# A change to a kernel

A Trainium2 kernel in Tile for eight cores. Each change is traced through the code before it is run; then its result is given, and at the end why.

## The inputs

From the reference program:

~~~python
kernel_name = 'mk_recurrent_d1_jaxref_r8_50cd53'
~~~

The reference program's inputs, by name, type and shape, before any split over the cores:

~~~text
L0_attn_hidden_states: bfloat16 [8, 512, 128]
L0_attn_Wq: bfloat16 [256, 128]
L0_attn_bq: bfloat16 [256]
L0_attn_Wk: bfloat16 [256, 128]
L0_attn_bk: bfloat16 [256]
L0_attn_Wv: bfloat16 [256, 128]
L0_attn_bv: bfloat16 [256]
L0_attn_Wo: bfloat16 [128, 256]
L0_attn_bo: bfloat16 [128]
L0_ffn_wq: bfloat16 [128, 128]
L0_ffn_wk: bfloat16 [128, 128]
L0_ffn_wv: bfloat16 [128, 128]
L0_ffn_wp: bfloat16 [128, 128]
L0_ffn_wo: bfloat16 [128, 128]
L0_ffn_ln1_g: bfloat16 [128]
L0_ffn_ln1_b: bfloat16 [128]
L0_ffn_ln2_g: bfloat16 [128]
L0_ffn_ln2_b: bfloat16 [128]
L0_ffn_sel_w: bfloat16 [128, 32]
L0_ffn_keys: bfloat16 [32, 128, 128]
L0_ffn_values: bfloat16 [32, 128, 128]
~~~

## The kernel

This version passes the check below.

~~~python
import numpy as np
import concourse.bass as bass
import concourse.tile as tile
from concourse import mybir
F32 = mybir.dt.float32
F16 = mybir.dt.float16
BF16 = mybir.dt.bfloat16
ALU = mybir.AluOpType
AF = mybir.ActivationFunctionType
AX = mybir.AxisListType
S, D, H, E = 512, 128, 16, 32
NF = 59
NKEEP = 54
R_Q = 2 * NF
R_M = R_Q + 8
NPE = 12
SHIFT = 70.0
R_OK = 1e33
def input_shard_spec():
    return {"L0_attn_hidden_states": (("core_a", "core_b", "hbm"), None, None)}
def _tables():
    f = 1.0 / 10000.0 ** (np.arange(0, D, 2, dtype=np.float64) / D)
    low = f[NKEEP:]
    n = NF - NKEEP
    lo2, hi2 = low[-1] ** 2, low[0] ** 2
    th = np.cos((2 * np.arange(n) + 1) * np.pi / (2 * n))
    nodes2 = (lo2 + hi2) / 2 + (hi2 - lo2) / 2 * th
    nodes = np.sqrt(nodes2)
    L = np.ones((n, len(low)))
    for a in range(n):
        for c in range(n):
            if c != a:
                L[a] *= (low**2 - nodes2[c]) / (nodes2[a] - nodes2[c])
    fr = np.concatenate([f[:NKEEP], nodes])
    csin = np.zeros((NF, 64))
    ccos = np.zeros((NF, 64))
    csin[:NKEEP, :NKEEP] = ccos[:NKEEP, :NKEEP] = np.eye(NKEEP)
    ccos[NKEEP:, NKEEP:] = L
    csin[NKEEP:, NKEEP:] = L * low[None, :] / nodes[:, None]
    mg = np.zeros((128, 2, 128))
    mg[:64, 0, :NF] = csin.T
    mg[64:, 0, NF:R_Q] = ccos.T
    mg[64:, 1, :NF] = ccos.T
    mg[:64, 1, NF:R_Q] = -csin.T
    ident_q = np.zeros((128, 2, 128))
    for g in range(4):
        for d in range(8):
            ident_q[32 * g + d, 0, R_Q + d] = 1.0
    tok = (4 * np.arange(128)[None, :] + np.arange(4)[:, None]).reshape(-1)
    ang = fr[:, None] * tok[None, :]
    phi = np.zeros((128, S))
    phi[:NF], phi[NF:R_Q] = np.sin(ang), np.cos(ang)
    phi[R_M] = 1.0
    rc = np.zeros((128, S))
    rs = np.zeros((128, S))
    rc[:NF] = rc[NF:R_Q] = np.cos(ang)
    rs[:NF] = rs[NF:R_Q] = np.sin(ang)
    rc[R_Q : R_Q + 8] = 1.0
    rot = np.concatenate([np.stack([rc[:, 256 * h : 256 * h + 256], rs[:, 256 * h : 256 * h + 256]], 1) for h in (0, 1)], 1)
    return mg, ident_q, phi, rot
def kernel(tc, ins, outs):
    nc = tc.nc
    out = outs[0]
    mg, ident_q, phi, rot_np = _tables()
    mgf = mg.reshape(128, 256)
    mg_hi = mgf.astype(np.float16)
    mg_lo = (mgf - mg_hi.astype(np.float64)).astype(np.float16)
    c_16 = nc.inline_tensor(
        np.concatenate([np.eye(128), mg_hi, mg_lo, ident_q.reshape(128, 256)], axis=1).astype(np.float16), name="c_16"
    )
    c_id32 = nc.inline_tensor(np.eye(128).astype(np.float32), name="c_id32")
    c_rot = nc.inline_tensor(rot_np.astype(np.float32).reshape(128, 1024), name="c_rot")
    sel = np.zeros((E, NPE, 128), np.float16)
    sel[np.arange(NPE), np.arange(NPE)] = 1.0
    c_sel = nc.inline_tensor(sel.reshape(E, NPE * 128), name="c_sel")
    c_phi = nc.inline_tensor(phi.astype(np.float16), name="c_phi")
    A = lambda n: ins["L0_attn_" + n]
    W = lambda n: ins["L0_ffn_" + n]
    v, s, g, t = nc.vector, nc.scalar, nc.gpsimd, nc.tensor
    sc8 = float(1.0 / np.sqrt(8.0))
    sc128 = float(1.0 / np.sqrt(128.0))
    with (
        tc.sbuf_pool(name="const", bufs=1) as cp,
        tc.sbuf_pool(name="work", bufs=3) as wk,
        tc.sbuf_pool(name="pbuf", bufs=4) as pb,
        tc.sbuf_pool(name="fallback", bufs=1) as fb,
        tc.psum_pool(name="ps_a", bufs=2) as psa,
        tc.psum_pool(name="ps_st", bufs=2) as pst,
        tc.psum_pool(name="ps_m", bufs=1) as psm,
        tc.psum_pool(name="ps_s", bufs=1) as pss,
        tc.manual_schedule(engines={mybir.EngineType.PE, mybir.EngineType.DVE, mybir.EngineType.Activation, mybir.EngineType.Pool}),
    ):
        s.preload_act_table_set("natural_log_exp_and_others")
        x = cp.tile([128, 4, 128], BF16, name="x")
        nc.sync.dma_start(out=x[:], in_=A("hidden_states").rearrange("o (p f) d -> p (o f) d", f=4))
        wraw = {n: cp.tile([128, 128], BF16, name="raw_" + n) for n in ("wq", "wk", "wp", "wv", "wo")}
        s.dma_start(out=wraw["wp"][:], in_=W("wp")[:, :])
        c16 = cp.tile([128, 896], F16, name="c16")
        s.dma_start(out=c16[:], in_=c_16[:, :])
        id16 = c16[:, 0:128]
        for n in ("wk", "wq"):
            s.dma_start(out=wraw[n][:], in_=W(n)[:, :])
        vecs = cp.tile([128, 4], BF16, name="vecs")
        ld = nc.sync.dma_start
        for k, n in enumerate(("ln1_g", "ln1_b")):
            ld(out=vecs[:, k : k + 1], in_=W(n).rearrange("(p o) -> p o", o=1))
        id32t = cp.tile([128, 128], F32, name="id32")
        id32 = id32t[:]
        ld(out=id32, in_=c_id32[:, :])
        kst = [cp.tile([128, 4, S], F16, name=f"kst{q}") for q in range(4)]
        aw = cp.tile([128, 3, 2, 128], BF16, name="aw")
        for k, n in enumerate(("Wq", "Wk")):
            ld(out=aw[:, k], in_=A(n).rearrange("(h p) d -> p h d", h=2))
        abq = cp.tile([128, 2, 2], BF16, name="abq")
        ld(out=abq[:, 0, :], in_=A("bq").rearrange("(h p) -> p h", h=2))
        ld(out=kst[0][:], in_=c_phi[:, :].unsqueeze(1).to_broadcast([128, 4, S]))
        rot = cp.tile([128, 2, 2, 256], F32, name="rot")
        rv = c_rot[:, :].rearrange("p (h a b) -> p h a b", h=2, a=2)
        ld(out=rot[:, 0], in_=rv[:, 0])
        ld(out=wraw["wv"][:], in_=W("wv")[:, :])
        ld(out=aw[:, 2], in_=A("Wv").rearrange("(h p) d -> p h d", h=2))
        awo = cp.tile([128, 2, 128], BF16, name="awo")
        ld(out=awo[:], in_=A("Wo").rearrange("d (h e) -> d h e", h=2))
        ld(out=abq[:, 1, :], in_=A("bv").rearrange("(h p) -> p h", h=2))
        abo = cp.tile([1, 128], BF16, name="abo")
        ld(out=abo[:], in_=A("bo").rearrange("(o d) -> o d", o=1))
        epst = cp.tile([128, 2], F32, name="epst")
        v.memset(epst[:, 0:1], 1e-5)
        v.memset(epst[:, 1:2], 1e-10)
        mhalf = cp.tile([128, 2], F32, name="mhalf")
        g.memset(mhalf[:], -0.5)
        wpsp = cp.tile([128, 4, 4, 32], BF16, name="wpsp")
        v.memset(wpsp[:], 0.0)
        wsp = cp.tile([128, 4, 4, 32], F16, name="wsp")
        g.memset(wsp[:], 0.0)
        ones = cp.tile([1, 128], BF16, name="ones")
        g.memset(ones[:], 1.0)
        vaug = cp.tile([128, 4, H, 9], F16, name="vaug")
        g.memset(vaug[:], 1.0)
        w16 = cp.tile([128, 3, 128], F16, name="w16")
        idb = cp.tile([128, 128], BF16, name="idb")
        vecf = cp.tile([128, 4], F32, name="vecf")
        g.tensor_copy(wpsp[:, :, :, 0:8], wraw["wp"][:].rearrange("p (t g d) -> p t g d", t=4, g=4))
        g.tensor_copy(w16[:, 0, :], wraw["wk"][:])
        g.tensor_copy(wsp[:, :, :, 0:8], wraw["wq"][:].rearrange("p (t g d) -> p t g d", t=4, g=4))
        g.tensor_copy(idb[:], id16)
        dummy = cp.tile([128, 512], BF16, name="dummy")
        v.memset(dummy[:], 0.0)
        idle_ps = pst.tile([128, 512], F32, name="idle_ps", tag="st")
        def warm(k):
            for _ in range(k):
                t.matmul(idle_ps[:], dummy[:, 0:128], dummy[:], start=True, stop=True)
        warm(9)
        st6 = wk.tile([128, 4, 6], F32, name="st6")
        mv = cp.tile([128, 4, 2], F32, name="mv")
        for b in range(4):
            v.bn_stats(st6[:, b, :], x[:, b, :])
        for b in range(4):
            v.bn_aggr(mv[:, b, :], st6[:, b, :])
        r12 = cp.tile([128, 2, 4], F32, name="r12")
        for k in (1, 0):
            s.activation(r12[:, k, :], mv[:, :, 1], AF.Ln, bias=epst[:, k : k + 1], scale=(1.0, 1.0 + 1e-5)[k])
            s.activation(r12[:, k, :], r12[:, k, :], AF.Exp, scale=-0.5)
        wg = cp.tile([128, 4, 256], F16, name="wg")
        wgm = cp.tile([128, 4, 4, 256], F16, name="wgm")
        v.memset(wgm[:, 0:2], 0.0)
        g.memset(wgm[:, 2:4], 0.0)
        def build_wg(q, copy):
            ps = pss.tile([128, 256], F32, name="wg_ps", tag="s")
            w = wpsp[:, q].rearrange("p g d -> p (g d)")
            t.matmul(ps[:], id16, c16[:, 640:896], start=True, stop=False)
            t.matmul(ps[:], w, c16[:, 128:384], start=False, stop=False)
            t.matmul(ps[:], w, c16[:, 384:640], start=False, stop=True)
            copy(wg[:, q], ps[:])
            for j in range(4):
                rows = slice(32 * j, 32 * j + 8)
                v.tensor_copy(wgm[rows, q, j, :], wg[rows, q, :])
        z = cp.tile([128, 4, 128], F32, name="z")
        xn16 = cp.tile([128, 4, 128], F16, name="xn16")
        nmr = cp.tile([128, 4], F32, name="nmr")
        v.tensor_copy(vecf[:, 0:2], vecs[:, 0:2])
        x1h = cp.tile([128, S], F16, name="x1h")
        x1f = cp.tile([128, S], F32, name="x1f")
        x1l = cp.tile([128, S], F16, name="x1l")
        halves = (slice(0, 256), slice(256, 512))
        zts = [psm.tile([128, 256], F32, name="zt_a", tag="m"), psa.tile([128, 256], F32, name="zt_b", tag="a")]
        v.scalar_tensor_tensor(nmr[:], mv[:, :, 0], -1.0, r12[:, 0, :], op0=ALU.mult, op1=ALU.mult)
        for b in range(4):
            v.tensor_scalar(z[:, b, :], x[:, b, :], mv[:, b, 0:1], r12[:, 1, b : b + 1], op0=ALU.subtract, op1=ALU.mult)
            t.transpose(zts[b // 2][:, 128 * (b % 2) : 128 * (b % 2) + 128], z[:, b, :], id32)
        for c, zt in zip(halves, zts):
            s.activation(x1h[:, c], zt[:], AF.Identity, scale=vecf[:, 0:1], bias=vecf[:, 1:2])
        for c, zt in zip(halves, zts):
            v.tensor_scalar(x1f[:, c], zt[:], vecf[:, 0:1], vecf[:, 1:2], op0=ALU.mult, op1=ALU.add)
        for c in halves:
            v.tensor_sub(x1l[:, c], x1f[:, c], x1h[:, c])
        build_wg(0, s.copy)
        warm(3)
        def xn16_block(b):
            s.activation(xn16[:, b, :], x[:, b, :], AF.Identity, scale=r12[:, 0, b : b + 1], bias=nmr[:, b : b + 1])
        kt = cp.tile([128, S], F16, name="kt")
        qt = [cp.tile([128, S], F16, name=f"qt{q}") for q in range(4)]
        selw = cp.tile([128, E], BF16, name="selw")
        sel16 = cp.tile([128, E], F16, name="sel16")
        ktd = nc.dram_tensor("ktd", [128, S], F16, kind="Internal")
        def k_rows(q):
            if q == 0:
                for j in range(4):
                    ld(out=kst[q][R_Q : R_Q + 8, j, :], in_=kt[8 * j : 8 * j + 8, :])
                ld(out=ktd[:, :], in_=kt[:])
            else:
                ld(out=kst[q][R_Q : R_Q + 8, :, :], in_=ktd[32 * q : 32 * q + 32, :].rearrange("(j d) c -> d j c", d=8))
        def q_proj(q, c, eng, pool=pst, tag="st"):
            ps = pool.tile([128, c.stop - c.start], F32, name="q_ps", tag=tag)
            w = wsp[:, q].rearrange("p g d -> p (g d)")
            t.matmul(ps[:], w, x1h[:, c], start=True, stop=False)
            t.matmul(ps[:], w, x1l[:, c], start=False, stop=True)
            if eng is s:
                s.activation(qt[q][:, c], ps[:], AF.Copy)
            else:
                v.tensor_copy(qt[q][:, c], ps[:])
        q_proj(0, halves[0], v, psm, "m")
        kt_ps = pst.tile([128, S], F32, name="kt_ps", tag="st")
        t.matmul(kt_ps[:], w16[:, 0, :], x1h[:], start=True, stop=False)
        t.matmul(kt_ps[:], w16[:, 0, :], x1l[:], start=False, stop=True)
        for b in range(4):
            xn16_block(b)
        s.activation(kt[:], kt_ps[:], AF.Copy)
        ld(out=kst[1][:], in_=c_phi[:, :].unsqueeze(1).to_broadcast([128, 4, S]))
        k_rows(0)
        for q in (2, 3):
            ld(out=kst[q][:], in_=c_phi[:, :].unsqueeze(1).to_broadcast([128, 4, S]))
        k_rows(1)
        def late_loads():
            for q in (2, 3):
                k_rows(q)
            ld(out=rot[:, 1], in_=rv[:, 1])
            for k, n in enumerate(("ln2_g", "ln2_b")):
                ld(out=vecs[:, 2 + k : 3 + k], in_=W(n).rearrange("(p o) -> p o", o=1))
            ld(out=selw[:], in_=W("sel_w")[:, :])
            ld(out=wraw["wo"][:], in_=W("wo")[:, :])
        acc = cp.tile([128, 4, H, 8], F16, name="acc")
        pvs = cp.tile([128, 2, 4, 2, 4, 9], F32, name="pvs")
        U = [cp.tile([128, 2, 4, 256], F16, name=f"U{q}") for q in range(4)]
        xn = cp.tile([128, 4, 128], F32, name="xn")
        unit = lambda n: (n // 16, n % 16 // 4, n % 4)
        PT, NEGM, SS = {}, {}, {}
        small = None
        def build_u(n):
            hf, q, j0 = unit(n)
            cols = slice(256 * hf, 256 * hf + 256)
            gps = [psa.tile([128, 2, 256], F32, name="g_ps", tag="a") for _ in range(2)]
            for k in range(2):
                for a in range(2):
                    t.matmul(
                        gps[k][:, a, :], wgm[:, q, j0 + k, 128 * a : 128 * (a + 1)], qt[q][:, cols], start=True, stop=True,
                    )
            for k in range(2):
                cs = wk.tile([128, 2, 256], F32, name="cs")
                v.tensor_mul(cs[:], gps[k][:], rot[:, hf])
                g.tensor_add(U[q][:, hf, j0 + k, :], cs[:, 0, :], cs[:, 1, :])
        def sample(n):
            hf, q, _ = unit(n)
            SS[n // 4] = ps = psa.tile([128, 8, 64], F32, name="ss_ps", tag="a")
            NEGM[n // 4] = wk.tile([128, 8], F32, name="negm")
            for k in range(8):
                j, b = k // 2, k % 2
                t.matmul(
                    ps[:, k, :], U[q][0:R_M, hf, j, 128 * b : 128 * (b + 1)], kst[q][0:R_M, j, 0:128:2],
                    start=True, stop=True,
                )
            v.tensor_reduce(NEGM[n // 4][:], ps[:], axis=AX.X, op=ALU.max, negate=True)
        def max_row(n):
            hf, q, _ = unit(n)
            ps = SS[n // 4][0:8, 0:2, :].rearrange("p a b -> p (a b)")
            t.transpose(ps, NEGM[n // 4][:], id32)
            mt = wk.tile([8, 128], F16, name="mt")
            v.tensor_scalar(mt[:], ps, -SHIFT / sc8, None, op0=ALU.add)
            ld(out=U[q][R_M : R_M + 1, hf].rearrange("o h (b p) -> o (h b) p", b=2), in_=mt[:])
        def scores(n):
            hf, q, j = unit(n)
            ps = pst.tile([128, 4, 256], F32, name="st_ps", tag="st")
            if 22 <= n < 31:
                t.matmul(ps[:, 0, :], dummy[:, 0:128], dummy[:, 0:256], start=True, stop=True)
            for jb in range(4):
                t.matmul(
                    ps[:, jb, :], kst[q][0 : R_M + 1, j, 128 * jb : 128 * (jb + 1)], U[q][0 : R_M + 1, hf, j, :],
                    start=True, stop=True,
                )
            PT[n] = pb.tile([128, 4, 256], BF16, name="pt")
            s.activation(PT[n][:], ps[:], AF.Exp, scale=sc8)
        def pv_of(n):
            k = 72 * (n // 4 % 2)
            return small[:, k : k + 72].rearrange("p (b h d) -> p b h d", b=2, h=4)
        def values(n):
            hf, q, j = unit(n)
            pv = pv_of(n)
            for b in range(2):
                for jb in range(4):
                    t.matmul(
                        pv[:, b, j, :], PT[n][:, jb, 128 * b : 128 * (b + 1)], vaug[:, jb, 4 * q + j, :],
                        start=jb == 0, stop=jb == 3,
                    )
        def normalize(n):
            hf, q, _ = unit(n)
            v.tensor_copy(pvs[:, hf, q].rearrange("p b h d -> p (b h d)"), pv_of(n).rearrange("p b h d -> p (b h d)"))
            rc_ = wk.tile([128, 2, 4], F32, name="rc")
            v.reciprocal(rc_[:], pvs[:, hf, q, :, :, 8])
            g.tensor_mul(
                acc[:, 2 * hf : 2 * hf + 2, 4 * q : 4 * q + 4, :], pvs[:, hf, q, :, :, 0:8],
                rc_[:].unsqueeze(3).to_broadcast([128, 2, 4, 8]),
            )
        flags = [cp.tile([1, 1], mybir.dt.int32, name=f"fl{hf}") for hf in range(2)]
        def unsafe(hf, pool, tag):
            mx = wk.tile([128, 1], F32, name="mx")
            v.tensor_reduce(mx[:], pvs[:, hf, :, :, :, 8].rearrange("p q b h -> p (q b) h"), axis=AX.XY, op=ALU.max)
            mc_ = wk.tile([128, 1], F32, name="mc_")
            v.tensor_scalar(mc_[:], mx[:], R_OK, None, op0=ALU.is_ge)
            yield
            ps = pool.tile([1, 128], F32, name="mx_ps", tag=tag)
            t.transpose(ps[:], mc_[:], id32)
            v.tensor_reduce(flags[hf][:], ps[:], axis=AX.X, op=ALU.max)
        def exact_if(hf):
            flag = nc.values_load(flags[hf][0:1, 0:1], min_val=0, max_val=1, skip_runtime_bounds_check_because="is_ge gives 0 or 1")
            with tc.If(flag > 0):
                for q in range(4):
                    with tc.For_i(0, 4, 1) as j:
                        uh = fb.tile([128, 256], F16, name="uh")
                        kh = fb.tile([128, S], F16, name="kh")
                        vh = fb.tile([128, 4, 9], F16, name="vh")
                        v.tensor_copy(uh[0:R_M], U[q][0:R_M, hf, bass.ds(j, 1), :].rearrange("p o i -> p (o i)"))
                        v.tensor_copy(kh[:], kst[q][:, bass.ds(j, 1), :].rearrange("p o i -> p (o i)"))
                        v.tensor_copy(vh[:], vaug[:, :, bass.ds(4 * q + j, 1), :].rearrange("p b o d -> p b (o d)"))
                        negm = fb.tile([128, 2], F32, name="negx")
                        for b in range(2):
                            ps = psa.tile([128, S], F32, name="sx_ps", tag="a")
                            t.matmul(ps[:], uh[0:R_M, 128 * b : 128 * (b + 1)], kh[0:R_M, :], start=True, stop=True)
                            v.tensor_reduce(negm[:, b : b + 1], ps[:], axis=AX.X, op=ALU.max, negate=True)
                        ps = psa.tile([2, 128], F32, name="mx2_ps", tag="a")
                        t.transpose(ps[:], negm[:], id32)
                        mt = fb.tile([2, 128], F16, name="mtx")
                        v.tensor_copy(mt[:], ps[:])
                        nc.sync.dma_start(out=uh[R_M : R_M + 1, :].rearrange("o (b p) -> o b p", b=2), in_=mt[:])
                        pt = fb.tile([128, 4, 256], BF16, name="ptx")
                        for c in range(2):
                            ps = psa.tile([128, 2, 256], F32, name="stx_ps", tag="a")
                            for k in range(2):
                                jb = 2 * c + k
                                t.matmul(ps[:, k, :], kh[0 : R_M + 1, 128 * jb : 128 * (jb + 1)], uh[0 : R_M + 1, :], start=True, stop=True)
                            s.activation(pt[:, 2 * c : 2 * c + 2, :], ps[:], AF.Exp, scale=sc8)
                        pv = psa.tile([128, 2, 9], F32, name="pvx", tag="a")
                        for b in range(2):
                            for jb in range(4):
                                t.matmul(pv[:, b, :], pt[:, jb, 128 * b : 128 * (b + 1)], vh[:, jb, :], start=jb == 0, stop=jb == 3)
                        rc_ = fb.tile([128, 2, 1], F32, name="rcx")
                        v.reciprocal(rc_[:], pv[:, :, 8:9])
                        ah = fb.tile([128, 2, 8], F16, name="ah")
                        v.tensor_mul(ah[:], pv[:, :, 0:8], rc_[:].to_broadcast([128, 2, 8]))
                        v.tensor_copy(acc[:, 2 * hf : 2 * hf + 2, bass.ds(4 * q + j, 1), :].rearrange("p b o d -> p b (o d)"), ah[:])
                for _ in project(hf, psa, "a", fb):
                    pass
        sout = cp.tile([128, 4, 128], F32, name="sout")
        def complex_attention():
            xt_ps = psm.tile([128, S], F16, name="xt_ps", tag="m")
            for b in range(4):
                t.transpose(xt_ps[:, 128 * b : 128 * (b + 1)], xn16[:, b, :], id16)
            xnt = cp.tile([128, S], F16, name="xnt")
            s.activation(xnt[:], xt_ps[:], AF.Copy)
            yield
            ps = psm.tile([128, 132], F32, name="mc_ps", tag="m")
            for h in range(2):
                t.matmul(ps[:, 0:128], aw[:, 0, h, :], aw[:, 1, h, :], start=h == 0, stop=h == 1)
            for h in range(2):
                t.matmul(ps[:, 128:129], aw[:, 1, h, :], abq[:, 0, h : h + 1], start=h == 0, stop=h == 1)
            mc = cp.tile([128, 128], F16, name="mc")
            s.activation(mc[:], ps[:, 0:128], AF.Copy)
            cb = cp.tile([128, 1], F32, name="cb")
            s.activation(cb[:], ps[:, 128:129], AF.Copy)
            yield
            ps = psm.tile([128, S], F32, name="tt_ps", tag="m")
            t.matmul(ps[:], mc[:], xnt[:], start=True, stop=True)
            tt = cp.tile([128, S], F16, name="tt")
            s.activation(tt[:], ps[:], AF.Identity, bias=cb[:, 0:1])
            yield
            nm = cp.tile([128, 4], F32, name="nm")
            csum = cp.tile([128, 4], F32, name="csum")
            pc = cp.tile([128, 4, S], BF16, name="pc")
            for b in range(4):
                ps = psm.tile([128, S], F32, name="sc_ps", tag="m")
                t.matmul(ps[:], tt[:, 128 * b : 128 * (b + 1)], xnt[:], start=True, stop=True)
                nmc = wk.tile([128, 1], F32, name="nmc")
                v.tensor_reduce(nmc[:], ps[:], axis=AX.X, op=ALU.max, negate=True)
                v.tensor_scalar(nm[:, b : b + 1], nmc[:], sc128, None, op0=ALU.mult)
                s.activation(pc[:, b, :], ps[:], AF.Exp, scale=sc128, bias=nm[:, b : b + 1], accum_out=csum[:, b : b + 1])
                yield
            ps = psm.tile([128, 2, 128], BF16, name="wot_ps", tag="m")
            for h in range(2):
                t.transpose(ps[:, h, :], awo[:, h, :], idb[:])
            wot = cp.tile([128, 2, 128], BF16, name="wot")
            s.activation(wot[:], ps[:], AF.Copy)
            yield
            ps = psm.tile([128, 2, 128], F32, name="nc_ps", tag="m")
            for h in range(2):
                t.matmul(ps[:, 0, :], aw[:, 2, h, :], wot[:, h, :], start=h == 0, stop=h == 1)
            for h in range(2):
                t.matmul(ps[0:1, 1, :], abq[:, 1, h : h + 1], wot[:, h, :], start=h == 0, stop=False)
            t.matmul(ps[0:1, 1, :], ones[0:1, 0:1], abo[:], start=False, stop=True)
            ncw = cp.tile([128, 128], F16, name="ncw")
            s.activation(ncw[:], ps[:, 0, :], AF.Copy)
            bor = cp.tile([1, 4, 128], BF16, name="bor")
            s.activation(bor[:], ps[0:1, 1, :].unsqueeze(1).to_broadcast([1, 4, 128]), AF.Copy)
            yield
            ps = psm.tile([128, 4, 128], F32, name="vo_ps", tag="m")
            t.matmul(ps[:].rearrange("p b d -> p (b d)"), ones[:], bor[:].rearrange("p b d -> p (b d)"), start=True, stop=False)
            for b in range(4):
                t.matmul(ps[:, b, :], xnt[:, 128 * b : 128 * (b + 1)], ncw[:], start=False, stop=b == 3)
            vo = cp.tile([128, 4, 128], F16, name="vo")
            s.activation(vo[:], ps[:], AF.Copy)
            yield
            pct = cp.tile([128, 4, S], BF16, name="pct")
            for jj in range(2):
                ps = psm.tile([128, 2, S], BF16, name="pct_ps", tag="m")
                for k in range(2):
                    for b in range(4):
                        jb = 2 * jj + k
                        t.transpose(ps[:, k, 128 * b : 128 * (b + 1)], pc[:, b, 128 * jb : 128 * (jb + 1)], idb[:])
                (s.copy if jj else v.tensor_copy)(pct[:, 2 * jj : 2 * jj + 2, :], ps[:])
                yield
            ps = psm.tile([128, 4, 128], F32, name="so_ps", tag="m")
            for b in range(4):
                for jb in range(4):
                    t.matmul(ps[:, b, :], pct[:, jb, 128 * b : 128 * (b + 1)], vo[:, jb, :], start=jb == 0, stop=jb == 3)
                if b == 1:
                    yield
            yield
            rs_ = cp.tile([128, 4], F32, name="rs_")
            v.reciprocal(rs_[:], csum[:])
            v.tensor_mul(sout[:], ps[:], rs_[:].unsqueeze(2).to_broadcast([128, 4, 128]))
        src = cp.tile([128, 4, 128], F32, name="src")
        selt = cp.tile([E, NPE * 128], F16, name="selt")
        gbc = [cp.tile([128, E, 256], F16, name=f"gbc{hf}") for hf in range(2)]
        x2 = [cp.tile([128, 256], F16, name=f"x2_{hf}") for hf in range(2)]
        gds = [nc.dram_tensor(f"gd{hf}", [E, 256], F16, kind="Internal") for hf in range(2)]
        def project(hf, pool, tag, wk=wk):
            bs = slice(2 * hf, 2 * hf + 2)
            ps = pool.tile([128, 256], F16, name="at_ps", tag=tag)
            for b in range(2):
                t.transpose(ps[:, 128 * b : 128 * (b + 1)], acc[:, 2 * hf + b].rearrange("p h d -> p (h d)"), id16)
            at = wk.tile([128, 256], F16, name="at")
            v.tensor_copy(at[:], ps[:])
            yield
            ps = pool.tile([128, 2, 128], F32, name="wo_ps", tag=tag)
            for b in range(2):
                t.matmul(ps[:, b, :], at[:, 128 * b : 128 * (b + 1)], w16[:, 2, :], start=True, stop=True)
            v.tensor_add(src[:, bs], ps[:], xn[:, bs])
            st2 = wk.tile([128, 2, 6], F32, name="st2")
            mv2 = wk.tile([128, 2, 2], F32, name="mv2")
            for b in range(2):
                v.bn_stats(st2[:, b, :], src[:, 2 * hf + b, :])
            for b in range(2):
                v.bn_aggr(mv2[:, b, :], st2[:, b, :])
            r3 = wk.tile([128, 2], F32, name="r3")
            v.tensor_scalar(r3[:], mv2[:, :, 1], 1e-5, None, op0=ALU.add)
            if hf == 0:
                g.tensor_tensor(r3[:], r3[:], mhalf[:], op=ALU.pow)
            else:
                s.activation(r3[:], r3[:], AF.Ln)
                s.activation(r3[:], r3[:], AF.Exp, scale=-0.5)
            yield
            z2 = wk.tile([128, 2, 128], F32, name="z2")
            for b in range(2):
                v.tensor_scalar(z2[:, b, :], src[:, 2 * hf + b, :], mv2[:, b, 0:1], r3[:, b : b + 1], op0=ALU.subtract, op1=ALU.mult)
            yield
            ps = pool.tile([128, 256], F32, name="z2_ps", tag=tag)
            for b in range(2):
                t.transpose(ps[:, 128 * b : 128 * (b + 1)], z2[:, b, :], id32)
            v.tensor_scalar(x2[hf][:], ps[:], vecf[:, 2:3], vecf[:, 3:4], op0=ALU.mult, op1=ALU.add)
        gts = [cp.tile([E, 256], F16, name=f"gt{hf}") for hf in range(2)]
        def gates(hf, pool, tag):
            lg_ps = pool.tile([128, 2, E], F32, name="lg_ps", tag=tag)
            for b in range(2):
                t.matmul(lg_ps[:, b, :], x2[hf][:, 128 * b : 128 * (b + 1)], sel16[:], start=True, stop=True)
            lg = wk.tile([128, 2, E], F32, name="lg")
            v.tensor_copy(lg[:], lg_ps[:])
            ex = wk.tile([128, 2, E], F32, name="ex")
            v.tensor_scalar(ex[:], lg[:], -80.0, None, op0=ALU.max)
            s.activation(ex[:], ex[:], AF.Exp, scale=-1.0)
            yield
            top = wk.tile([128, 2, 8], F32, name="top")
            for b in range(2):
                v.max(top[:, b, :], lg[:, b, :])
            v.tensor_scalar(ex[:], ex[:], 1.0, None, op0=ALU.add)
            v.reciprocal(ex[:], ex[:])
            gate = wk.tile([128, 2, E], F16, name="gate")
            for b in range(2):
                v.scalar_tensor_tensor(gate[:, b, :], lg[:, b, :], top[:, b, 3:4], ex[:, b, :], op0=ALU.is_ge, op1=ALU.mult)
            yield
            gt_ps = pool.tile([E, 256], F16, name="gt_ps", tag=tag)
            for b in range(2):
                t.transpose(gt_ps[:, 128 * b : 128 * (b + 1)], gate[:, b, :], id16)
            gt = gts[hf]
            v.tensor_copy(gt[:], gt_ps[:])
            gd = gds[hf]
            nc.sync.dma_start(out=gd[:, :], in_=gt[:])
            for lo, hi in ((0, 8), (8, 16), (16, 24), (24, 32)) if hf == 0 else ((NPE, 16), (16, 24), (24, 32)):
                nc.sync.dma_start(out=gbc[hf][:, lo:hi, :], in_=gd[lo:hi, :].unsqueeze(0).to_broadcast([128, hi - lo, 256]))
        def spread_gates(e, eng):
            ps = psa.tile([128, 2, 256], F32, name="gb_ps", tag="a")
            for k in range(2):
                t.matmul(ps[:, k, :], selt[:, 128 * (e + k) : 128 * (e + k + 1)], gts[1][:], start=True, stop=True)
            eng(gbc[1][:, e : e + 2, :], ps[:])
        mine = [cp.tile([128, 256], BF16, name=f"mine{hf}") for hf in range(2)]
        keys = cp.tile([128, E, 128], BF16, name="keys")
        vals = cp.tile([128, E, 128], BF16, name="vals")
        def load_experts():
            for q in range(8):
                sl = slice(4 * q, 4 * q + 4)
                ld(out=keys[:, sl, :], in_=W("keys")[sl].rearrange("e d h -> d e h"))
                ld(out=vals[:, sl, :], in_=W("values")[sl].rearrange("e h d -> h e d"))
        def experts(hf, tiles, ypool, ytag):
            y_ps = ypool.tile([128, 2, 128], F32, name="y_ps", tag=ytag)
            for b in range(2):
                t.matmul(
                    y_ps[:, b, :], id32, src[:, 2 * hf + b, :], start=b == 0, stop=False, skip_group_check=True,
                )
            late = None
            e0 = 0
            def second(e0, hg, per):
                for k in range(per):
                    e = e0 + k
                    for b in range(2):
                        t.matmul(
                            y_ps[:, b, :], hg[:, k, 128 * b : 128 * (b + 1)], vals[:, e, :],
                            start=False, stop=(e == E - 1), skip_group_check=True,
                        )
            for pool, tag, kinds in tiles:
                per = 2 * len(kinds)
                ps = pool.tile([128, per, 256], F32, name="h_ps", tag=tag)
                hg = pb.tile([128, 4, 256], F16, name="hg")
                hr = pb.tile([128, 4, 256], F16, name="hr")
                for k in range(per):
                    t.matmul(ps[:, k, :], keys[:, e0 + k, :], x2[hf][:], start=True, stop=True)
                for k, kind in enumerate(kinds):
                    if kind == "A":
                        s.activation(hr[:, 2 * k : 2 * k + 2, :], ps[:, 2 * k : 2 * k + 2, :], AF.Relu)
                yield
                for k, kind in enumerate(kinds):
                    sl = slice(2 * k, 2 * k + 2)
                    gb = gbc[hf][:, e0 + 2 * k : e0 + 2 * k + 2, :]
                    if kind == "D":
                        v.scalar_tensor_tensor(hg[:, sl, :], ps[:, sl, :], 0.0, gb, op0=ALU.max, op1=ALU.mult)
                    else:
                        v.tensor_mul(hg[:, sl, :], hr[:, sl, :], gb)
                if late:
                    second(*late)
                late = (e0, hg, per)
                e0 += per
                yield
            second(*late)
            assert e0 == E
            bs = slice(2 * hf, 2 * hf + 2)
            sg_ = wk.tile([128, 2, 128], F32, name="sg_")
            v.tensor_scalar(sg_[:], y_ps[:], -44.0, None, op0=ALU.max)
            s.activation(sg_[:], sg_[:], AF.Exp, scale=-1.0)
            ff = wk.tile([128, 2, 128], F32, name="ff")
            v.tensor_mul(ff[:], y_ps[:], sout[:, bs])
            s.activation(sg_[:], sg_[:], AF.Ln, bias=1.0)
            s.activation(sg_[:], sg_[:], AF.Exp, scale=-1.0)
            v.tensor_mul(ff[:], ff[:], sg_[:])
            v.tensor_add(mine[hf][:].rearrange("p (f d) -> p f d", f=2), ff[:], x[:, bs])
            yield
        done = object()
        step = lambda it: next(it, done)
        def drain(it):
            while step(it) is not done:
                pass
        cx = complex_attention()
        LEAD = 10
        pj0, pj1 = project(0, psm, "m"), project(1, pss, "s")
        gt0, gt1 = gates(0, psm, "m"), gates(1, pss, "s")
        un0, un1 = unsafe(0, psm, "m"), unsafe(1, psa, "a")
        full = slice(0, S)
        build_u(0)
        q_proj(1, full, s)
        build_wg(1, s.copy)
        step(cx)
        warm(1)
        build_u(2)
        q_proj(2, full, s)
        build_wg(2, s.copy)
        step(cx)
        warm(1)
        build_u(4)
        step(cx)
        q_proj(3, full, s)
        build_wg(3, s.copy)
        g.tensor_copy(w16[:, 1, :], wraw["wv"][:])
        build_u(6)
        warm(1)
        sample(3)
        step(cx)
        warm(2)
        max_row(3)
        late_loads()
        v_ps = pst.tile([128, 4, 128], F32, name="v_ps", tag="st")
        for b in range(4):
            t.matmul(v_ps[:, b, :], x1h[:, 128 * b : 128 * (b + 1)], w16[:, 1, :], start=True, stop=True)
        s.activation(vaug[:, :, :, 0:8], v_ps[:].rearrange("p b (h d) -> p b h d", d=8), AF.Copy)
        build_u(8)
        warm(2)
        step(cx)
        q_proj(0, halves[1], s)
        small = pss.tile([128, 512], F32, name="small", tag="s")
        for n in range(-1, 33):
            m = n + LEAD
            if n == 32:
                exact_if(0)
            if n + 1 < 32:
                scores(n + 1)
            if m % 4 == 2 and m < 38:
                max_row(m - 3)
            if n >= 1:
                values(n - 1)
                if n % 4 == 0:
                    normalize(n - 1)
            if m % 4 == 1 and m < 36:
                sample(m - 2)
            if m % 2 == 0 and m < 32:
                build_u(m)
            if n % 2 == 1 and 0 < n < 21:
                step(cx)
            if n == 4:
                for b in range(4):
                    g.tensor_scalar(xn[:, b, :], x[:, b, :], mv[:, b, 0:1], r12[:, 0, b : b + 1], op0=ALU.subtract, op1=ALU.mult)
                v.tensor_copy(vecf[:, 2:4], vecs[:, 2:4])
                g.tensor_copy(w16[:, 2, :], wraw["wo"][:])
                g.tensor_copy(sel16[:], selw[:])
                load_experts()
                ld(out=selt[:], in_=c_sel[:, :])
            if n in (20, 22):
                step(un0)
            if n in (21, 23, 24, 25):
                step(pj0)
            if n == 26:
                drain(pj0)
            if n in (27, 28, 30):
                step(gt0)
        drain(gt0)
        drain(cx)
        ST4 = (pst, "st")
        ex0 = experts(0, [(*ST4, "DA")] * 8, psm, "m")
        ex1 = experts(1, [(*ST4, "AA")] * 2 + [(*ST4, "DA")] * 6, pss, "s")
        step(un1)
        step(pj1)
        step(ex0)
        step(un1)
        while step(pj1) is not done:
            step(ex0)
            step(ex0)
        exact_if(1)
        while step(gt1) is not done:
            step(ex0)
            step(ex0)
        drain(ex0)
        step(ex1)
        for e in range(0, NPE, 2):
            spread_gates(e, v.tensor_copy if e % 6 == 2 else s.copy)
            if e % 4 == 2:
                step(ex1)
                step(ex1)
        drain(ex1)
        every = [cp.tile([128, 8, 256], BF16, name=f"every{hf}") for hf in range(2)]
        ov = out.rearrange("r (p f) d -> p r f d", p=128)
        with tc.collective(replica_groups=[list(range(8))], shared_outs=[every[0][:], every[1][:]], sems=2) as cc:
            for hf in range(2):
                inc = cc.remote_dma_broadcast_einops(every[hf][:], mine[hf][:], remote_sem=cc.sems[hf], repeat="R p f -> S p R f")
                cc.wait_inc(cc.sems[hf], inc, acquire=[every[hf][:]])
                nc.sync.dma_start(
                    out=ov[:, :, 2 * hf : 2 * hf + 2, :].rearrange("p r f d -> p r (f d)"), in_=every[hf][:]
                )
~~~

## The check

Each version is built for the chip and then run in the instruction-level simulator with its race detector on. The run must end, and the outputs must be finite and agree with the reference within bounds. A version can fail by a data race, a semaphore race, a deadlock, NaN or inf, wrong values, a read of memory that it has not written, or a refusal by the build. The simulator fills memory that was never written with NaN and refuses most reads of bytes that still belong to an earlier tile. Tile gives a tile its slot at its first write; tiles of one tag take their slots in the order in which the code first writes them, while other ready work may be reordered; a deadlock over slots is found when the kernel is built.

## Change 1, to the kernel above

~~~diff
--- before.py
+++ after.py
@@ -509,7 +509,7 @@
             for k in range(2):
                 t.matmul(ps[:, k, :], selt[:, 128 * (e + k) : 128 * (e + k + 1)], gts[1][:], start=True, stop=True)
             eng(gbc[1][:, e : e + 2, :], ps[:])
-        mine = [cp.tile([128, 256], BF16, name=f"mine{hf}") for hf in range(2)]
+        mine = [cp.tile([128, 128], BF16, name=f"mine{blk}") for blk in range(4)]
         keys = cp.tile([128, E, 128], BF16, name="keys")
         vals = cp.tile([128, E, 128], BF16, name="vals")
         def load_experts():
@@ -517,58 +517,82 @@
                 sl = slice(4 * q, 4 * q + 4)
                 ld(out=keys[:, sl, :], in_=W("keys")[sl].rearrange("e d h -> d e h"))
                 ld(out=vals[:, sl, :], in_=W("values")[sl].rearrange("e h d -> h e d"))
-        def experts(hf, tiles, ypool, ytag):
-            y_ps = ypool.tile([128, 2, 128], F32, name="y_ps", tag=ytag)
-            for b in range(2):
-                t.matmul(
-                    y_ps[:, b, :], id32, src[:, 2 * hf + b, :], start=b == 0, stop=False, skip_group_check=True,
-                )
-            late = None
-            e0 = 0
-            def second(e0, hg, per):
-                for k in range(per):
-                    e = e0 + k
-                    for b in range(2):
-                        t.matmul(
-                            y_ps[:, b, :], hg[:, k, 128 * b : 128 * (b + 1)], vals[:, e, :],
-                            start=False, stop=(e == E - 1), skip_group_check=True,
-                        )
-            for pool, tag, kinds in tiles:
-                per = 2 * len(kinds)
-                ps = pool.tile([128, per, 256], F32, name="h_ps", tag=tag)
-                hg = pb.tile([128, 4, 256], F16, name="hg")
-                hr = pb.tile([128, 4, 256], F16, name="hr")
-                for k in range(per):
-                    t.matmul(ps[:, k, :], keys[:, e0 + k, :], x2[hf][:], start=True, stop=True)
-                for k, kind in enumerate(kinds):
-                    if kind == "A":
-                        s.activation(hr[:, 2 * k : 2 * k + 2, :], ps[:, 2 * k : 2 * k + 2, :], AF.Relu)
-                yield
-                for k, kind in enumerate(kinds):
-                    sl = slice(2 * k, 2 * k + 2)
-                    gb = gbc[hf][:, e0 + 2 * k : e0 + 2 * k + 2, :]
-                    if kind == "D":
-                        v.scalar_tensor_tensor(hg[:, sl, :], ps[:, sl, :], 0.0, gb, op0=ALU.max, op1=ALU.mult)
+        class Stream:
+            LAG = 3
+            KINDS = "DAADAADA"
+            def __init__(self):
+                self.units = [(blk, u) for blk in range(4) for u in range(8)]
+                self.queue, self.todo, self.later, self.n, self.banks = [], [], [], 0, []
+            def bank(self):
+                if not self.banks:
+                    if self.n % 3 == 2:
+                        self.banks = [psa.tile([128, 4, 128], F32, name="h_ps", tag="a")]
                     else:
-                        v.tensor_mul(hg[:, sl, :], hr[:, sl, :], gb)
-                if late:
-                    second(*late)
-                late = (e0, hg, per)
-                e0 += per
-                yield
-            second(*late)
-            assert e0 == E
-            bs = slice(2 * hf, 2 * hf + 2)
-            sg_ = wk.tile([128, 2, 128], F32, name="sg_")
-            v.tensor_scalar(sg_[:], y_ps[:], -44.0, None, op0=ALU.max)
-            s.activation(sg_[:], sg_[:], AF.Exp, scale=-1.0)
-            ff = wk.tile([128, 2, 128], F32, name="ff")
-            v.tensor_mul(ff[:], y_ps[:], sout[:, bs])
-            s.activation(sg_[:], sg_[:], AF.Ln, bias=1.0)
-            s.activation(sg_[:], sg_[:], AF.Exp, scale=-1.0)
-            v.tensor_mul(ff[:], ff[:], sg_[:])
-            v.tensor_add(mine[hf][:].rearrange("p (f d) -> p f d", f=2), ff[:], x[:, bs])
-            yield
+                        two = pst.tile([128, 2, 4, 128], F32, name="h2_ps", tag="st")
+                        self.banks = [two[:, 0], two[:, 1]]
+                    self.n += 1
+                k = self.banks.pop(0)
+                return k if isinstance(k, bass.AP) else k[:]
+            def first(self, kind=None, gated=True):
+                blk, u = self.units.pop(0)
+                hf, c = blk // 2, slice(128 * (blk % 2), 128 * (blk % 2) + 128)
+                kind = kind or self.KINDS[u]
+                ps = self.bank()
+                hg = pb.tile([128, 4, 128], F16, name="hg", bufs=8)
+                hr = None
+                for k in range(4):
+                    t.matmul(ps[:, k, :], keys[:, 4 * u + k, :], x2[hf][:, c], start=True, stop=True)
+                if kind == "A":
+                    hr = pb.tile([128, 4, 128], F16, name="hr", bufs=8)
+                    s.activation(hr[:], ps, AF.Relu)
+                self.todo.append((blk, u, ps, hr, hg))
+                if gated:
+                    self.gate()
+            def gate(self):
+                while self.todo:
+                    blk, u, ps, hr, hg = self.todo.pop(0)
+                    gb = gbc[blk // 2][:, 4 * u : 4 * u + 4, 128 * (blk % 2) : 128 * (blk % 2) + 128]
+                    if hr is None:
+                        v.scalar_tensor_tensor(hg[:], ps, 0.0, gb, op0=ALU.max, op1=ALU.mult)
+                    else:
+                        v.tensor_mul(hg[:], hr[:], gb)
+                    self.queue.append((blk, u, hg))
+            def second(self):
+                blk, u, hg = self.queue.pop(0)
+                if u == 0:
+                    self.y = psm.tile([128, 128], F32, name="y_ps", tag="m")
+                    t.matmul(self.y[:], id32, src[:, blk, :], start=True, stop=False)
+                for k in range(4):
+                    t.matmul(self.y[:], hg[:, k, :], vals[:, 4 * u + k, :], start=False, stop=u == 7 and k == 3)
+                for f in [f for f in self.later if f[0] == u]:
+                    f[1]()
+                    self.later.remove(f)
+                if u == 7:
+                    self.final(blk)
+            def final(self, blk):
+                sg_ = wk.tile([128, 128], F32, name="sg_")
+                v.tensor_scalar(sg_[:], self.y[:], -44.0, None, op0=ALU.max)
+                s.activation(sg_[:], sg_[:], AF.Exp, scale=-1.0)
+                ff = wk.tile([128, 128], F32, name="ff")
+                v.tensor_mul(ff[:], self.y[:], sout[:, blk, :])
+                s.activation(sg_[:], sg_[:], AF.Ln, bias=1.0)
+                s.activation(sg_[:], sg_[:], AF.Exp, scale=-1.0)
+                def rest():
+                    v.tensor_mul(ff[:], ff[:], sg_[:])
+                    v.tensor_add(mine[blk][:], ff[:], x[:, blk, :])
+                if blk == 3:
+                    rest()
+                else:
+                    self.later.append((2, rest))
+            def step(self, k=1):
+                for _ in range(k):
+                    if self.units:
+                        self.first()
+                    if len(self.queue) > self.LAG or not self.units and self.queue:
+                        self.second()
+            def drain(self):
+                while self.units or self.queue:
+                    self.step()
         done = object()
         step = lambda it: next(it, done)
         def drain(it):
@@ -578,7 +602,7 @@
         LEAD = 10
         pj0, pj1 = project(0, psm, "m"), project(1, pss, "s")
         gt0, gt1 = gates(0, psm, "m"), gates(1, pss, "s")
-        un0, un1 = unsafe(0, psm, "m"), unsafe(1, psa, "a")
+        un0, un1 = unsafe(0, psm, "m"), unsafe(1, pss, "s")
         full = slice(0, S)
         build_u(0)
         q_proj(1, full, s)
@@ -627,7 +651,7 @@
                 sample(m - 2)
             if m % 2 == 0 and m < 32:
                 build_u(m)
-            if n % 2 == 1 and 0 < n < 21:
+            if n % 2 == 1 and 0 < n < 16 or n in (14, 16):
                 step(cx)
             if n == 4:
                 for b in range(4):
@@ -637,44 +661,41 @@
                 g.tensor_copy(sel16[:], selw[:])
                 load_experts()
                 ld(out=selt[:], in_=c_sel[:, :])
-            if n in (20, 22):
+            if n in (18, 20):
                 step(un0)
-            if n in (21, 23, 24, 25):
+            if n in (17, 19, 21, 22):
                 step(pj0)
-            if n == 26:
+            if n == 23:
                 drain(pj0)
-            if n in (27, 28, 30):
+            if n in (23, 24, 26):
                 step(gt0)
         drain(gt0)
         drain(cx)
-        ST4 = (pst, "st")
-        ex0 = experts(0, [(*ST4, "DA")] * 8, psm, "m")
-        ex1 = experts(1, [(*ST4, "AA")] * 2 + [(*ST4, "DA")] * 6, pss, "s")
+        st = Stream()
         step(un1)
         step(pj1)
-        step(ex0)
+        st.step()
         step(un1)
         while step(pj1) is not done:
-            step(ex0)
-            step(ex0)
+            st.step(2)
         exact_if(1)
         while step(gt1) is not done:
-            step(ex0)
-            step(ex0)
-        drain(ex0)
-        step(ex1)
+            st.step(2)
+        while st.units[0][0] < 2:
+            st.step()
         for e in range(0, NPE, 2):
+            if e in (0, 4, 8):
+                st.first("A", gated=False)
+            if st.queue:
+                st.second()
             spread_gates(e, v.tensor_copy if e % 6 == 2 else s.copy)
             if e % 4 == 2:
-                step(ex1)
-                step(ex1)
-        drain(ex1)
-        every = [cp.tile([128, 8, 256], BF16, name=f"every{hf}") for hf in range(2)]
+                st.gate()
+        st.drain()
+        every = [cp.tile([128, 8, 128], BF16, name=f"every{blk}") for blk in range(4)]
         ov = out.rearrange("r (p f) d -> p r f d", p=128)
-        with tc.collective(replica_groups=[list(range(8))], shared_outs=[every[0][:], every[1][:]], sems=2) as cc:
-            for hf in range(2):
-                inc = cc.remote_dma_broadcast_einops(every[hf][:], mine[hf][:], remote_sem=cc.sems[hf], repeat="R p f -> S p R f")
-                cc.wait_inc(cc.sems[hf], inc, acquire=[every[hf][:]])
-                nc.sync.dma_start(
-                    out=ov[:, :, 2 * hf : 2 * hf + 2, :].rearrange("p r f d -> p r (f d)"), in_=every[hf][:]
-                )
+        with tc.collective(replica_groups=[list(range(8))], shared_outs=[e[:] for e in every], sems=4) as cc:
+            for blk in range(4):
+                inc = cc.remote_dma_broadcast_einops(every[blk][:], mine[blk][:], remote_sem=cc.sems[blk], repeat="R p f -> S p R f")
+                cc.wait_inc(cc.sems[blk], inc, acquire=[every[blk][:]])
+                nc.sync.dma_start(out=ov[:, :, blk, :], in_=every[blk][:])
~~~

### Trace

1. Hunks in order.
 - `mine`: two [128,256] tiles become four [128,128], one per token block.
 - `experts` generators become class `Stream`: `h2_ps` on tag "st", `h_ps` on "a", `y_ps` on psm "m"; `hg`/`hr` are [128,4,128] with `bufs=8`.
 - `un1` moves from psa "a" to pss "s".
 - `cx`, `un0`, `pj0` and `gt0` steps move to earlier n.
 - The tail drives one `Stream`, interleaving `first(gated=False)`, `second`, `spread_gates` and `gate`.
 - `every` and the collective go from 2 pieces and semaphores to 4.

2. Sizes. `h2_ps` is 2·4·128·4 = 4096 B, two banks, the same as `st_ps`. `h_ps` and `gb_ps` are 2048 B, one bank. `y_ps` takes 512 B. PSUM stays psa 2 + pst 4 + psm 1 + pss 1 = 8 banks. `hg` was 4·2048 B and is 8·1024 B, likewise `hr`. `mine` and `every` keep their byte totals, and `sg_`/`ff` shrink. Space does not grow.

3. Does the earlier `cx` schedule still finish before another psm "m" user? Five steps run before the loop. Inside it n = 1,3,5,7,9,11,13,14,15,16 give ten more. The yields number xt 1, mc 1, tt 1, sc 4, wot 1, nc 1, vo 1, pct 2, so 2 = 14, so call 15 runs the reciprocal and the multiplication into `sout`. That call is at n=16. `so_ps` is held over n=14 to 16, and no other "m" tile is first written there. `pj0` starts at n=17, so the one slot is free by program order of its accessors.

4. Is `acc` for half 0 complete when `pj0` transposes it at n=17? `normalize(n - 1)` at n=16 handles unit 15, the last unit of half 0, and precedes n=17 in the code. Its Pool write to `acc` is a tracked dependency of the PE read. `xn`, `w16[:, 2, :]`, `sel16` and `vecf[:, 2:4]` are all written at n=4, before their readers.
 `pj0` steps at 17, 19, 21, 22 and is then exhausted; `un0` runs at 18 and 20. Each "m" tile (`at_ps`, `wo_ps`, `mx_ps`, `z2_ps`) is produced and consumed inside one step, so their interleaving leaves no tile open. `gt0` at 23 follows the `drain(pj0)` line, and 23, 24, 26 cover its three segments.

5. `un1` on pss: `small` has its last read in `normalize(31)` at n=32. The first `un1` segment has no PSUM. `pj1`'s first step writes `at_ps` on "s" and copies it out, then `un1`'s second segment writes `mx_ps` and reduces it to `flags[1]`. One slot suffices, and the flag precedes `exact_if(1)`.

6. How many units run before half 1's inputs exist? One `st.step()`, then `pj1` has three yields with one consumed, so the `while` body runs twice: 4 units, total 5. `gates(1)` has two yields: 4 more, total 9. The ninth unit is (1,0), which uses `x2[0]` and `gbc[0]`. The loop `while st.units[0][0] < 2` stops after 16 units. So (2,0) is not issued until `x2[1]` and `gts[1]` are written.

7. Bank walk for `bank()`: n=0 gives units 0,1; n=1 gives 2,3; n=2 (psa) gives 4; n=3 gives 5,6; n=4 gives 7,8; n=5 gives 9; n=6 gives 10,11; n=7 gives 12,13; n=8 gives 14; n=9 gives 15 and 16. At `exact_if(1)` exactly five units have run, so no half-used `two` straddles the If, and psa `h_ps` of unit 4 already has its reader issued.
 Could a slot cycle arise? A `two` is popped twice before another is created, and for each unit the PSUM reader is issued in `first` (Relu) or in `gate` directly after it (kind D). Ungated units are forced to "A", so their bank is read by ACT in `first`. Every reader precedes the write that reuses its slot, so the fixed per-engine order has no cycle.

8. PSUM collisions: `two[:, 0]` and `two[:, 1]` are separate 2 KiB banks, so PE filling one while DVE or ACT reads the other is a legal overlap. The Trainium skill's PSUM page says two engines collide per bank and quadrant. Four `start=True` matmuls in one bank write disjoint columns and none accumulates, so clearing bits there loses nothing.

9. `y_ps`: one tile per block, opened with `start=True` by the id32 product at u=0, then 32 accumulating matmuls with stop at u=7, k=3. It is a single group alone in its bank, so dropping `skip_group_check` removes no needed exemption. Both reads of `self.y` are issued in `final`, before the next block's u=0 matmul, so psm's one slot turns over.

10. Spread loop by hand. At entry the queue holds (1,5),(1,6),(1,7).
 - e=0: (2,0) goes to todo; second (1,5); gates 0:2 spread.
 - e=2: second (1,6); spread 2:4; gate (2,0), which reads `gbc[1]` 0:4.
 - e=4: first (2,1); second (1,7) and `final(1)`; spread 4:6.
 - e=6: second (2,0); spread 6:8; gate (2,1) reads 4:8.
 - e=8: first (2,2); second (2,1); spread 8:10.
 - e=10: queue empty, skipped by `if st.queue`; spread 10:12; gate (2,2) reads 8:12.
 Unit (2,3) reads 12:16, written by the DMA beginning at `NPE`. No gate is read before being written. At most 5 `hg` are live of 8.

11. `later`: block b's `rest` runs at u=2 of block b+1, and block 3's at once, so all four `mine` are written. The list being walked is a copy, so `remove` is safe. `sg_`/`ff` have 3 slots, with at most 2 in use. `drain` continues until units and queue are both empty; once units end, each step calls `second`.

12. Indexing and operands: c = 128·(blk%2) in `x2[blk//2]`, with `src`, `sout` and `x` all at blk, matches the old b within hf. `v.scalar_tensor_tensor` and `v.tensor_mul` each take at most one PSUM input, within the VectorE limit the Trainium skill states. Pool touches no PSUM here.

13. Collective: each block has its own semaphore `cc.sems[blk]`, its own `every` tile and its own `acquire`. Thus no wait can be met by another block's increment. `ov[:, :, blk, :]` is [128,8,128], the shape of `every[blk]`, and blk is the f index. The helper's limits on semaphores or descriptors are not printed; the same calls simply occur four times.

14. Weighing: no fault found. The riskiest new access is the delayed read of `gbc[1]` in `gate`, closed by `if e % 4 == 2: st.gate()` after the second spread of each quartet. The remaining doubt is the unseen `bufs=8` argument and four collective semaphores. The version is expected to pass.

Verdict before the run: it passes the check (chance of passing: 83 in 100).

### Result

The version passed the check.

## Why change 1 passed

A near version deadlocked:

~~~text
concourse.bass_interp.DeadlockException: Deadlock detected!
Tile at_ps_1036 (needed by I-1037, InstMatmult from kernel.py::448) is waiting for a slot of tag 'm' of pool 'ps_m' (bufs=1); all of that tag's slots are held by so_ps_969.
If the tiles on a line above must be live at the same time, raise bufs= for their tag or give some of them another tag.
Core 0, ins I-1038, InstMatmult from kernel.py::448 deadlocked waiting for instruction I-1037, InstMatmult from kernel.py::448 to start in instruction I-1038
Core 0, ins I-1040, InstTensorCopy from kernel.py::450 deadlocked waiting for instruction I-1037, InstMatmult from kernel.py::448 to complete in instruction I-1040
[cut]
~~~

From that version to this one:

~~~diff
--- before.py
+++ after.py
@@ -652,5 +652,5 @@
             if m % 2 == 0 and m < 32:
                 build_u(m)
-            if n % 2 == 1 and 0 < n < 21:
+            if n % 2 == 1 and 0 < n < 16 or n in (14, 16):
                 step(cx)
             if n == 4:
~~~

The easiest place to break was the single slot of `ps_m`, tag "m", when `pj0` moves up to n=17. `cx` has 14 yields, so its fifteenth call runs `v.tensor_mul(sout[:], ps[:], ...)`, the last read of `so_ps`. Five calls precede the loop. The condition `n % 2 == 1 and 0 < n < 16 or n in (14, 16)` gives ten more: 1, 3, 5, 7, 9, 11, 13, 14, 15, 16. So `so_ps` is first written at n=14 and last read at n=16, before `at_ps` at n=17.

The near version kept `0 < n < 21` on odd n alone. Call 13 then opens `so_ps` at n=15, call 14 runs at n=17 and call 15 only at n=19. At n=17 `pj0` wants `at_ps` while `so_ps` still awaits that read. On DVE, `v.tensor_copy(at[:], ps[:])` stands before the multiplication that would free the slot, and the copy waits for the transposes into `at_ps`. The message names this: `at_ps_1036` waits for a slot of 'm', held by `so_ps_969`, and `InstTensorCopy` I-1040 waits for I-1037.

The rule, from the message and the code's `bufs=1` and manual order: with one slot and a fixed order, a tile's last reader must not stand on its engine behind work that waits for the next tile of its tag.

The trace in hindsight. The forecast was right, and step 3 decided it: its 14 yields, five calls before the loop, ten inside and the end at n=16 all recount correctly, and the near version's message confirms that this slot was the real risk. Step 14 ranked the read of `gbc[1]` in `gate` as the riskiest access; the near run shows that the hand-over from `so_ps` to `at_ps` was at least as fragile, though step 3 had closed it. Step 13 and step 14 left the helper's limits on four semaphores and the `bufs=8` argument open because those lines are not printed; the pass settles that the build and the simulator accept both. It settles nothing about a chip.

To carry over. When work that shares a one-slot PSUM tag is moved earlier, count the generator's calls to the one that issues the old tile's last read, and check that it comes before the next tile of that tag is first written.
